# A change to a kernel

A Trainium2 kernel in raw Bass. Each change is traced through the code before it is run; then its result is given, and at the end why.

## The inputs

From the reference program:

~~~python
kernel_name = 'mk_macaron_d1_jaxref_r8_63a2c7'
_drawn_inputs = setup_inputs
def setup_inputs(seed: int=0):
    np.random.seed(seed)
    _w = jnp.asarray
    def _L0_attn_setup():
        import jax, jax.numpy as jnp
        import numpy as np
        HEADS = 16
        DIM_HEAD = 64
        key = jax.random.key(seed)
        ks = jax.random.split(key, 5)
        b, n, dim = (4, 256, 128)
        return {'x': jax.random.normal(ks[0], (b, n, dim), dtype=jnp.float32), 'Wq': jax.random.normal(ks[1], (dim, HEADS * DIM_HEAD), dtype=jnp.float32) * dim ** (-0.5), 'Wkv': jax.random.normal(ks[2], (dim, DIM_HEAD), dtype=jnp.float32) * dim ** (-0.5), 'null_kv': jax.random.normal(ks[3], (DIM_HEAD,), dtype=jnp.float32), 'Wout': jax.random.normal(ks[4], (HEADS * DIM_HEAD, dim), dtype=jnp.float32) * (HEADS * DIM_HEAD) ** (-0.5)}
    _L0_attn_in = _L0_attn_setup()
    def _L0_ffn_setup():
        import jax, jax.numpy as jnp
        import numpy as np
        N_HEADS = 16
        NUM_EXPERTS = 4
        TOP_K = 2
        D_MODEL = 128
        GATE_HID = 128
        key = jax.random.key(seed)
        ks = jax.random.split(key, 12)
        B, T, C, E = (2, 128, D_MODEL, NUM_EXPERTS)
        s = 1.0 / np.sqrt(C)
        return {'hidden_states': jax.random.normal(ks[0], (B, T, C), jnp.float32), 'Wq': jax.random.normal(ks[1], (E, C, C), jnp.float32) * s, 'bq': jnp.zeros((E, C), jnp.float32), 'Wk': jax.random.normal(ks[2], (E, C, C), jnp.float32) * s, 'bk': jnp.zeros((E, C), jnp.float32), 'Wv': jax.random.normal(ks[3], (E, C, C), jnp.float32) * s, 'bv': jnp.zeros((E, C), jnp.float32), 'Wg1': jax.random.normal(ks[4], (C, GATE_HID), jnp.float32) * s, 'bg1': jnp.zeros((GATE_HID,), jnp.float32), 'Wg2': jax.random.normal(ks[5], (GATE_HID, E), jnp.float32) / np.sqrt(GATE_HID), 'bg2': jnp.zeros((E,), jnp.float32), 'Wo': jax.random.normal(ks[6], (C, C), jnp.float32) * s, 'bo': jnp.zeros((C,), jnp.float32)}
    _L0_ffn_in = _L0_ffn_setup()
    _d = {'L0_attn_x': _L0_attn_in['x'], 'L0_attn_Wq': _L0_attn_in['Wq'], 'L0_attn_Wkv': _L0_attn_in['Wkv'], 'L0_attn_null_kv': _L0_attn_in['null_kv'], 'L0_attn_Wout': _L0_attn_in['Wout'], 'L0_ffn_Wq': _L0_ffn_in['Wq'], 'L0_ffn_bq': _L0_ffn_in['bq'], 'L0_ffn_Wk': _L0_ffn_in['Wk'], 'L0_ffn_bk': _L0_ffn_in['bk'], 'L0_ffn_Wv': _L0_ffn_in['Wv'], 'L0_ffn_bv': _L0_ffn_in['bv'], 'L0_ffn_Wg1': _L0_ffn_in['Wg1'], 'L0_ffn_bg1': _L0_ffn_in['bg1'], 'L0_ffn_Wg2': _L0_ffn_in['Wg2'], 'L0_ffn_bg2': _L0_ffn_in['bg2'], 'L0_ffn_Wo': _L0_ffn_in['Wo'], 'L0_ffn_bo': _L0_ffn_in['bo']}
    _x0 = _d['L0_attn_x']
    _d['L0_attn_x'] = jax.random.normal(jax.random.fold_in(jax.random.key(seed), 1), (2, 1024, 128), dtype=_x0.dtype)
    del _x0
    return _d
def setup_inputs(seed=0):
    import zlib
    import numpy as np
    out = dict(_drawn_inputs(seed))
    spreads = {'L0_ffn_bq': (0.0, 0.8),
     'L0_ffn_bk': (0.0, 2.0),
     'L0_ffn_bv': (0.0, 0.1),
     'L0_ffn_bg1': (0.0, 2.0),
     'L0_ffn_bg2': (0.0, 0.8),
     'L0_ffn_bo': (0.0, 0.1)}
    factors = {'L0_ffn_Wg1': 8.0}
    for name, (base, spread) in spreads.items():
        noise = np.random.default_rng([zlib.crc32(name.encode()), seed]).standard_normal(out[name].shape)
        drawn = base * np.exp(spread * noise) if base else spread * noise
        out[name] = jnp.asarray(drawn.astype(out[name].dtype))
    for name, factor in factors.items():
        out[name] = (out[name] * factor).astype(out[name].dtype)
    return out
~~~

## The kernel

This version passes the check below. Parts that the changes do not touch are left out, as marked.

~~~python
from contextlib import ExitStack
import concourse.bass as bass
from concourse import mybir
F32 = mybir.dt.float32
BF16 = mybir.dt.bfloat16
ALU = mybir.AluOpType
ACT = mybir.ActivationFunctionType
AX = mybir.AxisListType.X
P = 128
C = 128
EPS = 1e-5
def build(nc, x_in, a_wq, a_wkv, a_null, a_wout, f_wq, f_bq, f_wk, f_bk, f_wv, f_bv,
          f_wg1, f_bg1, f_wg2, f_bg2, f_wo, f_bo, out):
    B, T, _ = x_in.shape
    NT = T // P
    HALF = 512
    E = f_wq.shape[0]
    FH = 16
    FD = C // FH
# ... lines 20 to 26 stand in the diff
    KEYS = T + 1
    RING = 8
    A_LAG = 4
    MASKED = -1e30
    with ExitStack() as ctx:
        def sb(name, shape, dt=F32):
# ... lines 33 to 41 stand in the diff
        stats = sb("stats", [P, B * NT, 6])
# ... lines 43 to 56 left out
        wo_last = sb("wo_last", [P, C])
# ... lines 58 to 62 left out
        g_eq = sb("g_eq", [P, E, E])
# ... lines 64 to 71 stand in the diff
        null_sel = sb("null_sel", [P, PAIRS * AH])
# ... lines 73 to 84 left out
        def carve(shape, dt=F32):
            n = 1
            for k in shape:
                n *= k
            words = n if dt == F32 else (n + 1) // 2
            flat = arena[:, at[0]:at[0] + words]
            at[0] += words
            assert at[0] <= ARENA, at[0]
            if dt != F32:
                flat = flat.bitcast(dt)[:, 0:n]
            if len(shape) == 1:
                return flat
            names = "abcdef"[:len(shape)]
            return flat.rearrange(f"p ({' '.join(names)}) -> p {' '.join(names)}", **dict(zip(names, shape)))
# ... lines 99 to 110 left out
        kvf = carve([KEYS + 1])
        kvr = carve([KEYS + 1])
        at[0] = 0
# ... lines 114 to 121 stand in the diff
        o_unit = carve([2, HALF])
        o_last = carve([4, T // 4])
        num_last = carve([T // 4])
        den_last = carve([T // 4])
        ytmp = carve([4, C])
# ... lines 127 to 133 stand in the diff
        EXP_BANK = [0, 1, 2] * 5 + [1]
        MAX_BANK = [3, 5]
        PV_BANK = 7
        S_BANK = [3, 0]
# ... lines 138 to 141 left out
        wo_loaded = sem("wo_loaded")
# ... lines 143 to 175 left out
        const_ready = sem("const_ready")
# ... lines 177 to 196 left out
        part3_ready = sem("part3_ready")
# ... lines 198 to 211 stand in the diff
        o_ready = sem("o_ready")
        o_stored = [sem(f"o_stored_{g}") for g in range(2)]
        o_loaded = [sem(f"o_loaded_{b}") for b in range(B)]
        last_loaded = sem("last_loaded")
        last_ready = sem("last_ready")
        y_started = sem("y_started")
        den_ready = sem("den_ready")
# ... lines 219 to 223 left out
        STEPS = [(qh, hh, 4 * qh + k) for qh in range(2) for hh in range(2) for k in range(4)]
        NS = len(STEPS)
# ... lines 226 to 232 left out
        def q_uses(pg, first, h):
# ... lines 234 to 240 stand in the diff
        def _(sp):
            for b in range(B):
                sp.dma_start(x[:, b * NT:(b + 1) * NT, :], x_in[b].rearrange("(t p) c -> p t c", p=P)).then_inc(x_loaded[b], 16)
            for k, w in enumerate((f_wq, f_wk, f_wv)):
                sp.dma_start(w_experts[:, :, k, :], w.rearrange("e c d -> c e d")).then_inc(w_loaded, 16)
            sp.dma_start(w_experts[:, :, 3, :], f_bv.unsqueeze(0).broadcast_to([P, E, C])).then_inc(w_loaded, 16)
# ... lines 247 to 251 left out
            sp.dma_start(bg1[:, :], f_bg1.unsqueeze(1)).then_inc(w_loaded, 16)
# ... lines 253 to 331 stand in the diff
                    sp.wait_ge(proj_done, 2 * pg - 2)
                sp.dma_start(wq_pair[:, par, :], a_wq[:, bass.ds(pl * 2 * AD, 2 * AD)]).then_inc(wq_loaded[par], 16)
            def build_q_s(par, pg):
# ... lines 335 to 337 left out
                for hh in range(2):
                    rows = slice(hh * AD, (hh + 1) * AD)
# ... lines 340 to 342 left out
            def attention():
# ... lines 344 to 346 left out
                def body(b, pl, last):
                    for k in range(2):
                        pg = b * PAIRS + pl + k
                        if not (last and k == 1):
                            build_q_s((k + 1) % 2, pg + 1)
                        if not last:
                            nxt = pl + k + 2
                            load_wq(k, pg + 2, nxt % PAIRS if isinstance(nxt, int) else nxt)
# ... lines 355 to 369 left out
        def _(pool):
            nc.gpsimd.memset(ident[:, :], 1.0).then_inc(const_ready, 1)
            nc.gpsimd.memset(tri[:, :, :], 1.0).then_inc(const_ready, 1)
            pool.wait_ge(const_ready, 2)
            nc.gpsimd.affine_select(out=ident[:, :], in_=ident[:, :], compare_op=ALU.is_equal, fill=0.0, base=0,
# ... lines 375 to 381 stand in the diff
                pool.sem_inc(pool_waited, 1)
            nc.gpsimd.memset(causal[:, :], 0.0).then_inc(const_ready, 1)
            nc.gpsimd.tensor_copy(ident_bf[:, :], ident[:, :]).then_inc(const_ready, 1)
            nc.gpsimd.memset(null_sel[:, :], 0.0).then_inc(const_ready, 1)
            pool.wait_ge(const_ready, 8)
            nc.gpsimd.affine_select(out=causal[:, :], in_=causal[:, :], compare_op=ALU.is_ge, fill=MASKED, base=0,
                                    pattern=[[-1, P]], channel_multiplier=1).then_inc(const_ready, 1)
            pool.wait_ge(const_ready, 9)
            def split(f):
                for c in range(4):
                    k, s = c // 2, slice((c % 2) * HALF, (c % 2 + 1) * HALF)
                    pool.wait_ge(part1_ready, 4 * f + c + 1)
                    nc.gpsimd.tensor_tensor(qkr[:, k, s], qkf[:, k, s], parts[:, k, 0, s], ALU.subtract).then_inc(rest_ready, 1)
                for c in range(4):
                    k, s = c // 2, slice((c % 2) * HALF, (c % 2 + 1) * HALF)
                    pool.wait_ge(part2_ready, 4 * f + c + 1)
# ... lines 398 to 421 stand in the diff
                    pool.wait_ge(aw_loaded, 16 * 5)
                    for h in range(2):
                        nc.gpsimd.tensor_copy(null_sel[h * AD:(h + 1) * AD, h:h + (PAIRS - 1) * (AH + 2) + 1:AH + 2],
                                              null_col[h * AD:(h + 1) * AD, :].broadcast_to([AD, PAIRS])).then_inc(const_ready, 1)
                        pool.wait_ge(const_ready, 10 + h)
                for b in range(B):
                    split(ph * B + b)
                    if b == 0:
                        pool.wait_ge(part3_ready, 4 * (ph * B + 1))
                        pool.wait_ge(v_ready, 2 * (ph * B + 1))
                        for g in range(NB - 1):
                            prepare(g, ph * UNITS + g, g, ph == 0)
# ... lines 434 to 450 stand in the diff
                with pool.Fori(1, HB) as i:
                    body(i * NB, False)
                for i in range(HB, UNITS // NB):
                    body(i * NB, i == UNITS // NB - 1)
# ... lines 455 to 469 left out
            def attention():
                for h in range(2):
                    q_third(0, h)
                def body(pg, last):
                    for k in range(2):
                        for t in range(NS):
                            normalize(pg + k, t)
                            if t in Q_STEPS and not (last and k == 1):
                                q_third(pg + k + 1, Q_STEPS.index(t))
# ... lines 479 to 485 left out
        def _(act):
# ... lines 487 to 497 left out
            def hidden(f):
                act.wait_ge(hid_done, f + 1)
                nc.scalar.activation(hid[:, :], ps[:, GATE_BANK[f % 2], 0:1].to_broadcast([P, P]), ACT.Relu, bias=bg1[:, 0:1],
                                     scale=1.0 / T).then_inc(hid_ready, 1)
# ... lines 502 to 504 left out
            def split(f):
                for c in range(4):
                    k, s = c // 2, slice((c % 2) * HALF, (c % 2 + 1) * HALF)
                    act.wait_ge(qkf_ready, 4 * f + c + 1)
                    if f:
                        act.wait_ge(parts_stored, 96 * f)
                    nc.scalar.activation(parts[:, k, 0, s], qkf[:, k, s], ACT.Copy).then_inc(part1_ready, 1)
                for c in range(4):
                    k, s = c // 2, slice((c % 2) * HALF, (c % 2 + 1) * HALF)
                    act.wait_ge(rest_ready, 4 * f + c + 1)
                    nc.scalar.activation(parts[:, k, 1, s], qkr[:, k, s], ACT.Copy).then_inc(part2_ready, 1)
            def wait(semaphore, value):
                act.wait_ge(semaphore, value)
                act.sem_inc(act_waited, 1)
# ... lines 519 to 541 left out
            def a_exps(pg, t):
# ... lines 543 to 545 left out
                if t >= RING or not isinstance(pg, int) or pg >= 1:
                    before, pair = (t - RING, pg) if t >= RING else (NS + t - RING, pg - 1)
# ... lines 548 to 565 left out
            def attention():
# ... lines 567 to 584 left out
                def body(b, pl, switch, first, last):
                    for k in range(2):
                        pg = b * PAIRS + pl + k
                        turn = switch and k == 0
                        for t in range(NS):
                            if turn and t - 1 in P0_STEPS:
                                p0_evac(b - 1, P0_STEPS.index(t - 1), PV_BANK)
                            if t >= A_LAG:
                                a_evac(pg, t - A_LAG)
                            elif not (first and k == 0):
                                a_evac(pg - 1, NS + t - A_LAG)
                            if t - 1 in Q_STEPS and not (last and k == 1):
                                q_first(pg + 1, (k + 1) % 2, Q_STEPS.index(t - 1))
                            a_exps(pg, t)
                            if t - 1 in Q_STEPS and not (last and k == 1):
                                h = Q_STEPS.index(t - 1)
                                q_second(pg + 1, h, q_uses(pg, first and k == 0, h))
# ... lines 602 to 611 left out
                    p0_evac(B - 1, h, 2 + h)
# ... lines 613 to 630 stand in the diff
                    norm_std(1, 1)
# ... lines 632 to 638 left out
                if ph == 0:
# ... lines 640 to 652 stand in the diff
        @block.vector
        def _(dve):
            made = [0]
            def link(ins):
                made[0] += 1
                ins.then_inc(dve_link, 1)
                dve.wait_ge(dve_link, made[0])
# ... lines 660 to 681 left out
            def gating(f, b):
# ... lines 683 to 704 left out
                for e in range(E):
# ... lines 706 to 711 left out
                    else:
                        nc.vector.scalar_tensor_tensor(bm, be, ge, bm, ALU.mult, ALU.add)
                        ins = nc.vector.scalar_tensor_tensor(wm, we, ge, wm, ALU.mult, ALU.add)
# ... lines 715 to 718 left out
            def project(f, b):
                dve.wait_ge(mix_ready, f + 1)
                for c in range(4):
# ... lines 722 to 726 left out
                    nc.vector.tensor_scalar(qkf[:, k, s], ps[:, 2 + c, :], b_mix[:, b, k:k + 1], None, ALU.add).then_inc(qkf_ready, 1)
                for g in range(2):
                    dve.wait_ge(vproj_done, 2 * f + g + 1)
                    for t in range(4):
                        ins = nc.vector.tensor_tensor(
                            v_all[:, b * FH:(b + 1) * FH, 4 * g + t, :],
# ... lines 733 to 766 stand in the diff
                dve.wait_ge(wo_loaded, 16 * 6)
# ... lines 768 to 831 left out
            def attention():
# ... lines 833 to 837 left out
                def body(b, pl, switch, first, last):
                    for k in range(2):
                        pg = b * PAIRS + pl + k
                        turn = switch and k == 0
                        before = (b - 1, PAIRS - 1) if turn else (b, pl + k - 1)
                        for t in range(NS):
                            a_maximum(pg, t)
                            if t >= A_LAG:
                                a_evac(pg, t - A_LAG)
                            elif not (first and k == 0):
                                a_evac(pg - 1, NS + t - A_LAG)
                            if t >= 2:
                                a_recip(pg, b, pl + k, t - 2)
                            elif not (first and k == 0):
                                a_recip(pg - 1, *before, NS + t - 2)
                            if t - 1 == V0_STEPS[-1] and not (first and k == 0):
                                o_evac(pg - 1, before[1], 0)
                            if t - 1 in Q_STEPS and not (last and k == 1):
                                q_rests(pg + 1, Q_STEPS.index(t - 1))
                            if t - 1 == V1_STEPS[-1] and not (first and k == 0):
                                o_evac(pg - 1, before[1], 1)
                            if turn and t - 1 in Y_STEPS:
                                add_out(b - 1, Y_STEPS.index(t - 1), PV_BANK)
# ... lines 861 to 877 left out
            def ffn(ph):
# ... lines 879 to 881 left out
                if ph == 0:
                    gating(0, 0)
# ... lines 884 to 897 stand in the diff
                if ph == 0:
# ... lines 899 to 909 left out
        def _(pe):
# ... lines 911 to 925 left out
            def project(f, b):
# ... lines 927 to 930 left out
                for c in range(4):
                    nc.tensor.matmul(ps[:, 2 + c, :], w_mix[:, b, c // 2, :], xnT[:, b, (c % 2) * HALF:(c % 2 + 1) * HALF],
                                     start=True, stop=True).then_inc(qk_done, 1)
                for g in range(2):
                    for t in range(4):
# ... lines 936 to 987 stand in the diff
                    pe.wait_ge(on_ready[0], 2 * ph + g + 1)
# ... lines 989 to 993 left out
            def finish_1(ph):
                pe.wait_ge(on_ready[1], 2 * ph + 2)
                pe.wait_ge(x_ready, 8 * ph + 2)
                for k in range(NT):
                    ins = nc.tensor.matmul(ps[:, Y_BANK[k // 2], k % 2 * C:(k % 2 + 1) * C], num[0:P - LR, 1, k * P:(k + 1) * P],
                                           wo[0:P - LR, :], start=k % 2 == 0, stop=False, skip_group_check=True)
                ins.then_inc(y_started, 1)
            def finish_last(ph):
# ... lines 1002 to 1008 stand in the diff
# ... lines 1009 to 1028 left out
            def a_score_tile(pg, b, par, t):
# ... lines 1030 to 1036 left out
                for c0 in range(0, n, HALF):
                    c1 = min(n, c0 + HALF)
                    m0, m1 = max(c0, 1 + qt * P), c1
                    bank = S_BANK[t % 2] + c0 // HALF
# ... lines 1041 to 1057 left out
            def a_values(pg, b, qh, k0, part):
                nk = 4 * (qh + 1)
                if part == 0:
                    last = [s for s in range(NS) if STEPS[s][0] == qh][-1]
# ... lines 1062 to 1085 left out
            def attention():
# ... lines 1087 to 1098 left out
                def body(b, pl, switch, first, last):
# ... lines 1100 to 1156 left out
            def ffn(ph):
# ... lines 1158 to 1163 left out
                    project(0, 0)
# ... lines 1165 to 1183 stand in the diff
                    pe.wait_ge(xnT_ready, 2 * B + 2)
# ... lines 1185 to 1211 left out
~~~

## The check

Each version is built for the chip and then run in the instruction-level simulator with its race detector on. The run must end, and the outputs must be finite and agree with the reference within bounds. A version can fail by a data race, a semaphore race, a deadlock, NaN or inf, wrong values, a read of memory that it has not written, or a refusal by the build. The simulator fills memory that was never written with NaN and refuses most reads of bytes that still belong to an earlier tile. The race detector takes semaphore waits and drains, with what follows from them, as order. Queue order serves between TensorE's matmuls and transposes, except in the row-tile case below; on another engine it does not order a compute instruction's write after an earlier compute instruction's read, whatever the distance. It also counts as data races, when nothing orders them, two engines on one PSUM bank and 32-partition quadrant, reads included; two matmuls from different row tiles of one tiling mode into one bank and quadrant; and two Pool instructions in which different Q7 cores both read or both write the same 16 partitions, the cores being counted from each operand's start partition. A wait on an engine's compute instruction covers its earlier compute instructions. Most reads of SBUF or PSUM bytes last written under another tensor's name are refused, padding included.

## Change 1, to the kernel above

~~~diff
--- before.py
+++ after.py
@@ -20,7 +20,10 @@
     F_SCALE = float(FD) ** -0.5
     UNITS = B * FH
     NB = 4
-    SHIFT = 6
+    AHEAD = 2
+    PRODUCTS = ((0, 0), (0, 1), (0, 2), (1, 0), (1, 1), (2, 0))
+    SR = len(PRODUCTS) * FD
+    ROWS = P // 2
     AH, AD = 16, a_wkv.shape[1]
     PAIRS = AH // 2
     A_SCALE = float(AD) ** -0.5
@@ -33,9 +36,9 @@
             return ctx.enter_context(nc.sbuf_tensor(name, shape, dt))
         def sem(name):
             return ctx.enter_context(nc.semaphore(name))
-        q_parts_dram = nc.dram_tensor("q_parts_dram", [UNITS, 3, FD, T], BF16)
-        k_parts_dram = nc.dram_tensor("k_parts_dram", [UNITS, 3, FD, T], BF16)
-        o_dram = nc.dram_tensor("o_dram", [UNITS, FD, 2, 4, HALF], F32)
+        stack_dram = nc.dram_tensor("stack_dram", [UNITS, len(PRODUCTS), FD, 2, T], BF16)
+        max_dram = nc.dram_tensor("max_dram", [NB, P, 32], BF16)
+        o_dram = nc.dram_tensor("o_dram", [UNITS // 2, 4, 2, 2 * FD, HALF], F32)
         x = sb("x", [P, B * NT, C])
         xn = sb("xn", [P, NT, C])
         xnT = sb("xnT", [P, B, T])
@@ -64,8 +67,8 @@
         g_s = sb("g_s", [P, 8, E])
         gate = sb("gate", [P, B, E])
         neg_max = sb("neg_max", [P, NB, NT])
-        max_parts = sb("max_parts", [P, 32], BF16)
-        max_T = sb("max_T", [P, 32], BF16)
+        max_parts = sb("max_parts", [P, 2, 32], BF16)
+        max_T = sb("max_T", [P, 2, 32], BF16)
         wkv2 = sb("wkv2", [P, 2, AD])
         wout = sb("wout", [P, PAIRS, C])
         null_col = sb("null_col", [P, 1])
@@ -114,8 +117,7 @@
         qkf = carve([2, T])
         qkr = carve([2, T])
         at[0] = Q_S_AT
-        q_stack = carve([NB, T], BF16)
-        k_stack = carve([NB, T], BF16)
+        stack = carve([NB, 2, T], BF16)
         v_unit = carve([NB, NT, 32])
         parts = carve([2, 3, T], BF16)
         v_all = carve([UNITS, NT, FD])
@@ -127,7 +129,7 @@
         assert at[0] <= PROBS_T_AT
         at[0] = PROBS_T_AT
         probs = carve([2 * NT, HALF])
-        o_all = carve([B, 2, 2, T])
+        o_all = carve([B, 4, 2, HALF])
         num = carve([B, T])
         den = carve([B, T])
         ps = ctx.enter_context(nc.psum_tensor("ps", [P, 8, HALF], F32))
@@ -198,14 +200,15 @@
         parts_stored = sem("parts_stored")
         pool_waited = sem("pool_waited")
         stacks_loaded = [sem(f"stacks_loaded_{g}") for g in range(NB)]
-        rows_zeroed = sem("rows_zeroed")
         stacks_clear = sem("stacks_clear")
         v_unit_ready = sem("v_unit_ready")
         max_scores = sem("max_scores")
         max_read = sem("max_read")
         max_T_ready = sem("max_T_ready")
-        max_link = sem("max_link")
-        max_rows = sem("max_rows")
+        max_hi = sem("max_hi")
+        max_lo = sem("max_lo")
+        max_written = [sem(f"max_written_{g}") for g in range(NB)]
+        max_rows = [sem(f"max_rows_{g}") for g in range(NB)]
         scores_done = sem("scores_done")
         probs_ready = sem("probs_ready")
         pv_done = sem("pv_done")
@@ -234,7 +237,8 @@
             return (2 if first else 4 * pg + 1) + h
         N_USES = sum(len(v) for v in USES)
         HB = FH // NB + 1
-        LR = NB * FD
+        LR = 2 * FD
+        PAIRS_B = FH // 2
         TB = 2 * NT
         block = ctx.enter_context(nc.Block())
         @block.sync
@@ -253,79 +257,93 @@
             sp.dma_start(bg2[:, :], f_bg2.unsqueeze(0).broadcast_to([P, E])).then_inc(w_loaded, 16)
             sp.dma_start(wo[:, :], f_wo).then_inc(wo_loaded, 16)
             for k in range(4):
-                sp.dma_start(wo_last[k * LR:(k + 1) * LR, :], f_wo[P - LR:P, :]).then_inc(wo_loaded, 16)
+                sp.dma_start(wo_last[32 * k:32 * k + LR, :], f_wo[P - LR:P, :]).then_inc(wo_loaded, 16)
             sp.dma_start(bo[:, :], f_bo.unsqueeze(0).broadcast_to([P, C])).then_inc(wo_loaded, 16)
             for h in range(2):
                 sp.dma_start(wkv2[:, h, :], a_wkv).then_inc(aw_loaded, 16)
                 sp.dma_start(null_col[h * AD:(h + 1) * AD, :], a_null.unsqueeze(1)).then_inc(aw_loaded, 16)
             sp.dma_start(wout[:, :, :], a_wout.rearrange("(p q) c -> q p c", q=P)).then_inc(aw_loaded, 16)
-            sp.sem_inc(max_rows, 16)
+            for s in range(2):
+                sp.sem_inc(o_stored[s], 16)
             def store_parts(f, b):
                 for i, part_ready in enumerate((part1_ready, part2_ready, part3_ready)):
                     sp.wait_ge(part_ready, 4 * f + 4)
-                    for k, dram in enumerate((q_parts_dram, k_parts_dram)):
-                        sp.dma_start(dram.ap()[b * FH:(b + 1) * FH, i],
-                                     parts[:, k, i, :]).then_inc(parts_stored, 16)
-            def load_stacks(g, u, ul, first):
-                if not first:
-                    sp.wait_ge(scores_done, TB * u - TB * (NB - 1))
-                sp.dma_start(q_stack[0:72, g, :],
-                             q_parts_dram.ap()[bass.ds(ul, 1)].rearrange("u i d t -> u (i d) t").broadcast_to([3, 3 * FD, T])
-                             ).then_inc(stacks_loaded[g], 16)
-                for j in range(3):
-                    sp.dma_start(k_stack[24 * j:24 * j + 24, g, :],
-                                 k_parts_dram.ap()[bass.ds(ul, 1), j].broadcast_to([3, FD, T])).then_inc(stacks_loaded[g], 16)
-            def store_o(g, u, ul):
-                sp.wait_ge(o_ready, u + 1)
-                for q in range(4):
-                    sp.dma_start(o_dram.ap()[bass.ds(ul, 1), :, :, q, :].rearrange("u d k c -> (u d k) c"),
-                                 o_unit[32 * q:32 * q + 2 * FD, g % 2, :]).then_inc(o_stored[g % 2], 16)
-            def max_rows_in(g, u):
-                sp.wait_ge(max_T_ready, u + 1)
-                for part in range(2):
-                    for blk in range(4):
-                        sp.dma_start(
-                            q_stack[96 + part:97 + part, g, :].rearrange("p (t b c) -> p t b c", t=NT, b=4)[:, :, blk, :],
-                            max_T[32 * blk + NT * part:32 * blk + NT * part + NT, :]).then_inc(max_rows, 16)
+                    for p, pair in enumerate(PRODUCTS):
+                        for k in range(2):
+                            if pair[k] == i:
+                                sp.dma_start(stack_dram.ap()[b * FH:(b + 1) * FH, p, :, k, :],
+                                             parts[:, k, i, :]).then_inc(parts_stored, 16)
+            def load_stack(g, it, ul):
+                if not isinstance(it, int) or it >= 1:
+                    sp.wait_ge(scores_done, TB * NB * it + TB * g + TB - TB * NB)
+                for h in range(2):
+                    sp.dma_start(stack[h * ROWS:h * ROWS + SR, g, :, :].rearrange("p k t -> p (k t)"),
+                                 stack_dram.ap()[bass.ds(ul, 1)].rearrange("u i d k t -> (u i d) (k t)")
+                                 ).then_inc(stacks_loaded[g], 16)
+            def max_rows_out(g, it):
+                sp.wait_ge(max_T_ready, NB * it + g + 1)
+                if not isinstance(it, int) or it >= 1:
+                    sp.wait_ge(max_rows[g], 64 * it)
+                sp.dma_start(max_dram.ap()[g], max_T[:, g % 2, :]).then_inc(max_written[g], 16)
+            def max_rows_in(g, it):
+                sp.wait_ge(max_written[g], 16 * it + 16)
+                for h in range(2):
+                    for k in range(2):
+                        row, j0 = h * ROWS + SR + k, k * NT + h * NT // 2
+                        sp.dma_start(stack[row:row + 1, g, 0, h * HALF:(h + 1) * HALF].rearrange("p (t b c) -> p t b c", t=NT // 2, b=4),
+                                     max_dram.ap()[g].rearrange("(b j) c -> j b c", b=4)[j0:j0 + NT // 2].unsqueeze(0)
+                                     ).then_inc(max_rows[g], 16)
+            def store_o(s, it, pl):
+                sp.wait_ge(o_ready, 2 * it + s + 1)
+                sp.dma_start(o_dram.ap()[bass.ds(pl, 1)].rearrange("n q k r c -> (n q k r) c"),
+                             o_unit[:, s, :]).then_inc(o_stored[s], 16)
             def ffn(ph):
+                i0 = ph * UNITS // NB
                 for b in range(B):
                     store_parts(ph * B + b, b)
-                    sp.wait_ge(parts_stored, 96 * (B * ph + b + 1))
+                    sp.wait_ge(parts_stored, 16 * 2 * len(PRODUCTS) * (B * ph + b + 1))
                     if b == 0:
-                        sp.wait_ge(stacks_clear, 5 * ph + 4)
+                        sp.wait_ge(stacks_clear, 4 * ph + 3)
                         for g in range(NB):
-                            load_stacks(g, ph * UNITS + g, g, ph == 0)
-                max_rows_in(0, ph * UNITS)
-                def load_o(b, u0, u1, stored):
-                    for par in range(2):
-                        sp.wait_ge(o_stored[par], 32 * UNITS * ph + 64 * ((stored + 1 - par) // 2))
-                    sp.dma_start(o_all[(u0 - b * FH) * FD:(u1 - b * FH) * FD, b].rearrange("p k a t -> p (k a t)"),
-                                 o_dram.ap()[u0:u1].rearrange("u d k q c -> (u d) (k q c)")).then_inc(o_loaded[b], 16)
-                def body(ul, first, last):
+                            load_stack(g, i0, g)
+                max_rows_out(0, i0)
+                max_rows_in(0, i0)
+                def load_o(n):
+                    b, m = n // PAIRS_B, n % PAIRS_B
+                    sp.wait_ge(o_stored[n % 2], 16 * (i0 + n // 2 + 1) + 16)
+                    sp.dma_start(o_all[LR * m:LR * m + LR, b].rearrange("p q k c -> p (q k) c"),
+                                 o_dram.ap()[n].rearrange("q k r c -> r (q k) c")).then_inc(o_loaded[b], 16)
+                def body(i, first, last):
                     for g in range(NB):
-                        u = ph * UNITS + ul + g
+                        after = (i0 + i + 1, 0) if g == NB - 1 else (i0 + i, g + 1)
+                        if not (first and g == 0) and not (last and g > 0):
+                            load_stack((g - 1) % NB, i0 + i + (1 if g else 0), i * NB + (g + NB - 1))
                         if not (last and g == NB - 1):
-                            max_rows_in((g + 1) % NB, u + 1)
-                        if isinstance(ul, int) and ul == HB * NB and g == 0:
-                            load_o(0, 0, FH, ul - 1)
-                        if last and g == 1:
-                            load_o(1, FH, UNITS - NB, ul)
-                        if not (first and g == 0):
-                            store_o((g - 1) % NB, u - 1, ul + g - 1)
-                        if not last:
-                            load_stacks(g, u + NB, ul + g + NB, False)
+                            max_rows_out(after[1], after[0])
+                        if g == 0 and not first:
+                            store_o(1, i0 + i - 1, i * 2 - 1)
+                        if g == 2:
+                            store_o(0, i0 + i, i * 2)
+                        if not (last and g == NB - 1):
+                            max_rows_in(after[1], after[0])
+                        if isinstance(i, int) and i == HB - 1 and g < 2:
+                            for n in range(g * PAIRS_B // 2, (g + 1) * PAIRS_B // 2):
+                                load_o(n)
+                        if isinstance(i, int) and i > HB - 1 and g == 1:
+                            load_o(2 * i - 1)
+                        if isinstance(i, int) and i >= HB - 1 and g == 3:
+                            load_o(2 * i)
                 body(0, True, False)
-                with sp.Fori(1, HB) as i:
-                    body(i * NB, False, False)
-                for i in range(HB, UNITS // NB):
-                    body(i * NB, False, i == UNITS // NB - 1)
-                store_o(NB - 1, (ph + 1) * UNITS - 1, UNITS - 1)
-                for par in range(2):
-                    sp.wait_ge(o_stored[par], 32 * UNITS * (ph + 1))
+                with sp.Fori(1, HB - 1) as i:
+                    body(i, False, False)
+                for i in range(HB - 1, UNITS // NB):
+                    body(i, False, i == UNITS // NB - 1)
+                store_o(1, i0 + UNITS // NB - 1, UNITS // 2 - 1)
+                sp.wait_ge(o_stored[1], 16 * (i0 + UNITS // NB) + 16)
                 for k in range(4):
                     s = slice((k % 2) * (T // 4), (k % 2 + 1) * (T // 4))
-                    sp.dma_start(o_last[k * LR:(k + 1) * LR, :, :],
-                                 o_dram.ap()[UNITS - NB:UNITS].rearrange("u d k q c -> (u d) (k q) c")[:, k // 2::2, s]
+                    sp.dma_start(o_last[32 * k:32 * k + LR, :, :],
+                                 o_dram.ap()[UNITS // 2 - 1, k // 2 * 2:k // 2 * 2 + 2].rearrange("a k r c -> r (a k) c")[:, :, s]
                                  ).then_inc(last_loaded, 16)
             def load_wq(par, pg, pl):
                 if not isinstance(pg, int) or pg >= 2:
@@ -375,7 +393,7 @@
                                     pattern=[[-1, P]], channel_multiplier=1).then_inc(const_ready, 1)
             nc.gpsimd.affine_select(out=tri[:, :, :], in_=tri[:, :, :], compare_op=ALU.is_ge, fill=0.0, base=-1,
                                     pattern=[[1, E], [-1, E]], channel_multiplier=0).then_inc(const_ready, 1)
-            nc.gpsimd.memset(max_parts[:, :], 0.0).then_inc(const_ready, 1)
+            nc.gpsimd.memset(max_parts[:, :, :], 0.0).then_inc(const_ready, 1)
             pool.wait_ge(const_ready, 5)
             def wait(semaphore, value):
                 pool.wait_ge(semaphore, value)
@@ -398,24 +416,32 @@
                     nc.gpsimd.tensor_tensor(parts[:, k, 2, s], qkr[:, k, s], parts[:, k, 1, s], ALU.subtract).then_inc(part3_ready, 1)
             def prepare(g, u, ul, first):
                 if not first:
-                    wait(scores_done, TB * u - TB * (NB - 1))
                     wait(pv_done, NT // 2 * u - NT // 2 * (NB - 1))
-                nc.gpsimd.memset(q_stack[96:98, g, :], 0.0).then_inc(rows_zeroed, 1)
-                wait(rows_zeroed, u + 1)
-                nc.gpsimd.tensor_copy(v_unit[:, g, :, 0:2 * FD:2],
+                c0 = g % 2 * FD
+                nc.gpsimd.tensor_copy(v_unit[:, g, :, c0:c0 + FD],
                                       v_all[:, bass.ds(ul, 1), :, :].rearrange("p u k d -> p (u k) d")).then_inc(v_unit_ready, 1)
                 wait(v_unit_ready, u + 1)
+            def max_split(g, u):
+                wait(max_read, 2 + NT * u + NT)
+                if not isinstance(u, int) or u >= 2:
+                    wait(max_T_ready, u - 1)
+                hi, lo = max_parts[:, g % 2, 0:NT], max_parts[:, g % 2, NT:2 * NT]
+                nc.gpsimd.tensor_copy(hi, neg_max[:, g, :]).then_inc(max_hi, 1)
+                wait(max_hi, u + 1)
+                nc.gpsimd.tensor_tensor(lo, neg_max[:, g, :], hi, ALU.subtract).then_inc(max_lo, 1)
+                wait(max_lo, u + 1)
             def clear_stacks(ph):
                 if ph:
                     pool.wait_ge(a_scores, NS * PAIRS * B)
-                nc.gpsimd.memset(q_stack[:, :, :], 0.0).then_inc(stacks_clear, 1)
-                nc.gpsimd.memset(k_stack[:, :, :], 0.0).then_inc(stacks_clear, 1)
+                nc.gpsimd.memset(stack[:, :, 1, :], 1.0).then_inc(stacks_clear, 1)
                 nc.gpsimd.memset(v_unit[:, :, :, :], 0.0).then_inc(stacks_clear, 1)
-                pool.wait_ge(stacks_clear, 5 * ph + 3)
-                nc.gpsimd.memset(k_stack[96:98, :, :], 1.0).then_inc(stacks_clear, 1)
-                pool.wait_ge(stacks_clear, 5 * ph + 4)
-                nc.gpsimd.memset(v_unit[:, :, :, 1:2 * FD:2], 1.0).then_inc(stacks_clear, 1)
-                pool.wait_ge(stacks_clear, 5 * ph + 5)
+                nc.gpsimd.memset(o_last[:, :, :], 1.0).then_inc(stacks_clear, 1)
+                pool.wait_ge(stacks_clear, 4 * ph + 3)
+                for g in range(NB):
+                    c0 = 2 * FD + g % 2 * FD
+                    ins = nc.gpsimd.memset(v_unit[:, g, :, c0:c0 + FD], 1.0)
+                ins.then_inc(stacks_clear, 1)
+                pool.wait_ge(stacks_clear, 4 * ph + 4)
             def ffn(ph):
                 clear_stacks(ph)
                 if ph == 0:
@@ -434,17 +460,21 @@
                 pool.wait_ge(part3_ready, 4 * B * (ph + 1))
                 pool.wait_ge(v_ready, 2 * B * (ph + 1))
                 def sums():
-                    pool.wait_ge(o_loaded[0], 16 * (ph + 1))
+                    pool.wait_ge(o_loaded[0], 16 * PAIRS_B * (ph + 1))
                     for g in range(2):
                         s = slice(g * HALF, (g + 1) * HALF)
                         for kind, total in ((1, den), (0, num)):
-                            nc.gpsimd.tensor_tensor(total[:, 0, s], o_all[:, 0, kind, 0, s], o_all[:, 0, kind, 1, s],
+                            nc.gpsimd.tensor_tensor(total[:, 0, s], o_all[:, 0, 2 * g, kind, :], o_all[:, 0, 2 * g + 1, kind, :],
                                                     ALU.add).then_inc(den_ready, 1)
                     pool.wait_ge(den_ready, 4 * (ph + 1))
+                max_split(0, ph * UNITS)
                 def body(ul, last):
                     for g in range(NB):
+                        if not (last and g == NB - 1):
+                            max_split((g + 1) % NB, ph * UNITS + ul + g + 1)
                         if not last or g == 0:
-                            prepare((g - 1) % NB, ph * UNITS + ul + g - 1 + NB, ul + g - 1 + NB, False)
+                            prepare((g - 1) % NB, ph * UNITS + ul + g - 1 + NB, ul + g - 1 + NB,
+                                    ph == 0 and isinstance(ul, int) and ul + g == 0)
                         if isinstance(ul, int) and ul == HB * NB and g == 1:
                             sums()
                 body(0, False)
@@ -613,18 +643,21 @@
                 hidden(B)
                 gate_exp(B)
                 split(B)
-            def evacuate(g, u):
-                act.wait_ge(pv_done, NT // 2 * u + NT // 2)
-                act.wait_ge(o_stored[g % 2], 32 * (u - g % 2))
-                nc.scalar.activation(o_unit[:, g % 2, :], ps[:, PV_BANK, :], ACT.Copy).then_inc(o_ready, 1)
-            def exps(g, u, first):
+            def evacuate(s, it):
+                act.wait_ge(pv_done, NT // 2 * NB * it + NT // 2 * (2 * s + 2))
+                act.wait_ge(o_stored[s], 16 * it + 16)
+                nc.scalar.activation(o_unit[:, s, :], ps[:, PV_BANK, :], ACT.Copy).then_inc(o_ready, 1)
+            def exps(g, it, first):
+                u = NB * it + g
                 for t in range(TB):
                     act.wait_ge(scores_done, TB * u + t + 1)
                     if t % 4 == 0 and not first:
                         act.wait_ge(pv_done, NT // 2 * u - NT // 2 + t // 4 + 1)
                     nc.scalar.activation(probs[:, t, :], ps[:, EXP_BANK[t], :], ACT.Exp, scale=F_SCALE).then_inc(probs_ready, 1)
-                    if t == 4 and not first:
-                        evacuate((g - 1) % NB, u - 1)
+                    if t == 4 and g == 0 and not first:
+                        evacuate(1, it - 1)
+                    if t == 4 and g == 2:
+                        evacuate(0, it)
             def ffn(ph):
                 if ph == 0:
                     norm_std(0, 0)
@@ -640,13 +673,14 @@
                     split(0)
                 gate_exp(ph * B + 1)
                 split(ph * B + 1)
-                def body(ul, first):
+                i0 = ph * UNITS // NB
+                def body(it, first):
                     for g in range(NB):
-                        exps(g, ph * UNITS + ul + g, first and g == 0)
-                body(0, True)
+                        exps(g, it, first and g == 0)
+                body(i0, True)
                 with act.Fori(1, UNITS // NB) as i:
-                    body(i * NB, False)
-                evacuate(NB - 1, ph * UNITS + UNITS - 1)
+                    body(i + i0, False)
+                evacuate(1, i0 + UNITS // NB - 1)
             ffn(0)
             attention()
             ffn(1)
@@ -733,34 +767,37 @@
                             ps[:, 6 + g, t * C:(t + 1) * C].rearrange("p (h d) -> p h d", d=FD),
                             w_mix[:, b, 3, :].rearrange("p (h d) -> p h d", d=FD), ALU.add)
                     ins.then_inc(v_ready, 1)
-            def maxima(g, u):
+            def max_transpose(g, it):
+                dve.wait_ge(max_lo, NB * it + g + 1)
+                if g >= 2:
+                    dve.wait_ge(max_written[g - 2], 16 * it + 16)
+                elif not isinstance(it, int) or it >= 1:
+                    dve.wait_ge(max_written[g + 2], 16 * it)
+                nc.vector.transpose(max_T[:, g % 2, :], max_parts[:, g % 2, :]).then_inc(max_T_ready, 1)
+            def maxima(g, it, first):
+                u = NB * it + g
                 for t in range(NT):
                     dve.wait_ge(max_scores, NT * u + t + 1)
                     bank = MAX_BANK[t % 2]
                     nc.vector.tensor_reduce(neg_max[:, g, t:t + 1], ps[:, bank:bank + 2, :].rearrange("p a b -> p (a b)"), AX,
                                             ALU.max, negate=True).then_inc(max_read, 1)
-                dve.wait_ge(max_read, 2 + NT * u + NT)
-                nc.vector.tensor_copy(max_parts[:, 0:NT], neg_max[:, g, :]).then_inc(max_link, 1)
-                dve.wait_ge(max_link, 2 * u + 1)
-                nc.vector.tensor_tensor(max_parts[:, NT:2 * NT], neg_max[:, g, :], max_parts[:, 0:NT], ALU.subtract).then_inc(max_link, 1)
-                dve.wait_ge(max_link, 2 * u + 2)
-                dve.wait_ge(max_rows, 128 * u + 16)
-                nc.vector.transpose(max_T[:, :], max_parts[:, :]).then_inc(max_T_ready, 1)
+                    if t == 1 and not first:
+                        max_transpose((g - 1) % NB, it if g else it - 1)
             def recip_0(ph, g):
                 dve.wait_ge(den_ready, 4 * (ph + 1))
                 s = slice(g * HALF, (g + 1) * HALF)
                 nc.vector.reciprocal(den[:, 0, s], den[:, 0, s]).then_inc(den_rec, 1)
             def normalize_1(ph, g):
-                dve.wait_ge(o_loaded[1], 16 * (ph + 1))
+                dve.wait_ge(o_loaded[1], 16 * (PAIRS_B - 1) * (ph + 1))
                 s, r = slice(g * HALF, (g + 1) * HALF), slice(0, P - LR)
-                link(nc.vector.tensor_tensor(den[r, 1, s], o_all[r, 1, 1, 0, s], o_all[r, 1, 1, 1, s], ALU.add))
-                nc.vector.tensor_tensor(num[r, 1, s], o_all[r, 1, 0, 0, s], o_all[r, 1, 0, 1, s], ALU.add)
+                link(nc.vector.tensor_tensor(den[r, 1, s], o_all[r, 1, 2 * g, 1, :], o_all[r, 1, 2 * g + 1, 1, :], ALU.add))
+                nc.vector.tensor_tensor(num[r, 1, s], o_all[r, 1, 2 * g, 0, :], o_all[r, 1, 2 * g + 1, 0, :], ALU.add)
                 link(nc.vector.reciprocal(den[r, 1, s], den[r, 1, s]))
                 nc.vector.tensor_tensor(num[r, 1, s], num[r, 1, s], den[r, 1, s], ALU.mult).then_inc(on_ready[1], 1)
             def normalize_last(ph):
                 dve.wait_ge(last_loaded, 64 * (ph + 1))
-                link(nc.vector.tensor_tensor(den_last[:, :], o_last[:, 2, :], o_last[:, 3, :], ALU.add))
-                nc.vector.tensor_tensor(num_last[:, :], o_last[:, 0, :], o_last[:, 1, :], ALU.add)
+                link(nc.vector.tensor_tensor(den_last[:, :], o_last[:, 1, :], o_last[:, 3, :], ALU.add))
+                nc.vector.tensor_tensor(num_last[:, :], o_last[:, 0, :], o_last[:, 2, :], ALU.add)
                 link(nc.vector.reciprocal(den_last[:, :], den_last[:, :]))
                 nc.vector.tensor_tensor(num_last[:, :], num_last[:, :], den_last[:, :], ALU.mult).then_inc(last_ready, 1)
             def finish(f, b):
@@ -884,14 +921,18 @@
                     project(0, 0)
                 gating(ph * B + 1, 1)
                 project(ph * B + 1, 1)
-                with dve.Fori(0, HB) as i:
+                i0 = ph * UNITS // NB
+                for g in range(NB):
+                    maxima(g, i0, g == 0)
+                with dve.Fori(1, HB) as i:
                     for g in range(NB):
-                        maxima(g, ph * UNITS + i * NB + g)
+                        maxima(g, i + i0, False)
                 for i in range(HB, UNITS // NB):
                     for g in range(NB):
-                        maxima(g, ph * UNITS + i * NB + g)
+                        maxima(g, i0 + i, False)
                     if i < HB + 2:
                         recip_0(ph, i - HB)
+                max_transpose(NB - 1, i0 + UNITS // NB - 1)
                 for g in range(2):
                     normalize_1(ph, g)
                 finish(ph * B, 0)
@@ -936,52 +977,54 @@
                         ins = nc.tensor.matmul(ps[:, 6 + g, t * C:(t + 1) * C], xnT[:, b, (4 * g + t) * P:(4 * g + t + 1) * P],
                                                w_mix[:, b, 2, :], start=True, stop=True)
                     ins.then_inc(vproj_done, 1)
-            def max_tile(g, u, t):
+            def max_tile(g, it, t):
+                u = NB * it + g
                 if t == 0:
-                    pe.wait_ge(stacks_loaded[g], 64 // NB * (u - g) + 64)
-                    pe.wait_ge(rows_zeroed, u + 1)
+                    pe.wait_ge(stacks_loaded[g], 32 * it + 32)
                 pe.wait_ge(max_read, NT * u + t + 1)
                 bank = MAX_BANK[t % 2]
-                for h in range(2):
-                    ins = nc.tensor.matmul(ps[:, bank + h, :], q_stack[:, g, t * P:(t + 1) * P],
-                                           k_stack[:, g, h * HALF:(h + 1) * HALF], start=True, stop=True)
+                for h in (1, 0):
+                    rows = slice(h * ROWS, h * ROWS + SR)
+                    ins = nc.tensor.matmul(ps[:, bank + h, :], stack[rows, g, 0, t * P:(t + 1) * P],
+                                           stack[rows, g, 1, h * HALF:(h + 1) * HALF], start=True, stop=True)
                 ins.then_inc(max_scores, 1)
-            def score_tile(g, u, kt, h):
+            def score_tile(g, it, kt, h):
+                u = NB * it + g
                 if kt == 0 and h == 0:
-                    pe.wait_ge(max_rows, 128 * u + 128 + 16)
+                    pe.wait_ge(max_rows[g], 64 * it + 64)
                 t = 2 * kt + h
+                rows = slice(h * ROWS, h * ROWS + SR + 2)
                 bank = EXP_BANK[t]
                 before = max([s for s in range(t) if EXP_BANK[s] == bank] + [max(s for s in range(TB) if EXP_BANK[s] == bank) - TB
                                                                              if t < 3 else -TB])
                 pe.wait_ge(probs_ready, TB + TB * u + before + 1)
-                ins = nc.tensor.matmul(ps[:, bank, :], k_stack[:, g, kt * P:(kt + 1) * P],
-                                       q_stack[:, g, h * HALF:(h + 1) * HALF], start=True, stop=True)
+                ins = nc.tensor.matmul(ps[:, bank, :], stack[rows, g, 1, kt * P:(kt + 1) * P],
+                                       stack[rows, g, 0, h * HALF:(h + 1) * HALF], start=True, stop=True)
                 ins.then_inc(scores_done, 1)
-            def values(g, u, j):
+            def values(g, it, j):
+                u = NB * it + g
                 if j == 0:
                     pe.wait_ge(v_unit_ready, u + 1)
-                    pe.wait_ge(o_ready, u)
+                    if g % 2 == 0 and not (isinstance(it, int) and 2 * it + g // 2 == 0):
+                        pe.wait_ge(o_ready, 2 * it + g // 2)
                 pe.wait_ge(probs_ready, TB + TB * u + 4 * j + 4)
                 for t in range(4 * j, 4 * j + 4):
-                    col = 32 * (t % 4)
+                    col = 32 * (t % 2 * 2 + t // 2 % 2)
                     ins = nc.tensor.matmul(ps[col:col + 32, PV_BANK, :], v_unit[:, g, t // 2, :], probs[:, t, :],
-                                           start=j == 0, stop=j == NT // 2 - 1)
+                                           start=j == 0 and g % 2 == 0, stop=j == NT // 2 - 1 and g % 2 == 1)
                 ins.then_inc(pv_done, 1)
-            LAG = 2
-            def unit(g, u, first, ahead):
+            def unit(g, it, first, ahead):
                 for kt in range(NT):
-                    score_tile(g, u, kt, 0)
-                    if kt < NT - SHIFT and ahead > 0:
-                        max_tile((g + 1) % NB, u + 1, SHIFT + kt)
-                    elif kt >= NT - SHIFT and ahead > 1:
-                        max_tile((g + 2) % NB, u + 2, kt - (NT - SHIFT))
-                    score_tile(g, u, kt, 1)
+                    score_tile(g, it, kt, 0)
+                    if ahead:
+                        max_tile((g + AHEAD) % NB, it + (g + AHEAD) // NB, kt)
+                    score_tile(g, it, kt, 1)
                     if kt % 2 == 1:
                         j = kt // 2 - 1
                         if j >= 0:
-                            values(g, u, j)
+                            values(g, it, j)
                         elif not first:
-                            values((g - 1) % NB, u - 1, NT // 2 - 1)
+                            values((g - 1) % NB, it if g else it - 1, NT // 2 - 1)
             def finish_0(ph):
                 pe.wait_ge(wo_loaded, 16 * 6)
                 for g in range(2):
@@ -1002,7 +1045,7 @@
                 pe.wait_ge(y_started, ph + 1)
                 pe.wait_ge(last_ready, ph + 1)
                 for k in range(NT):
-                    r = slice(k // 2 * LR, (k // 2 + 1) * LR)
+                    r = slice(k // 2 * 32, k // 2 * 32 + LR)
                     ins = nc.tensor.matmul(ps[:, Y_BANK[k // 2], k % 2 * C:(k % 2 + 1) * C], num_last[r, (k % 2) * P:(k % 2 + 1) * P],
                                            wo_last[r, :], start=False, stop=k % 2 == 1, skip_group_check=True)
                     if k % 4 == 3:
@@ -1165,19 +1208,18 @@
                 project(ph * B + 1, 1)
                 pe.wait_ge(qkf_ready, 4 * B * (ph + 1))
                 pe.wait_ge(v_ready, 2 * B * (ph + 1))
-                u0 = ph * UNITS
-                for t in range(NT):
-                    max_tile(0, u0, t)
-                for t in range(SHIFT):
-                    max_tile(1, u0 + 1, t)
+                i0, last = ph * UNITS // NB, (ph + 1) * UNITS // NB - 1
+                for g in range(AHEAD):
+                    for t in range(NT):
+                        max_tile(g, i0, t)
                 for g in range(NB):
-                    unit(g, u0 + g, g == 0, NB)
+                    unit(g, i0, g == 0, True)
                 with pe.Fori(1, UNITS // NB - 1) as i:
                     for g in range(NB):
-                        unit(g, i * NB + (u0 + g), False, NB)
+                        unit(g, i + i0, False, True)
                 for g in range(NB):
-                    unit(g, u0 + UNITS - NB + g, False, NB - 1 - g)
-                values(NB - 1, u0 + UNITS - 1, NT // 2 - 1)
+                    unit(g, last, False, g + AHEAD < NB)
+                values(NB - 1, last, NT // 2 - 1)
                 finish_0(ph)
                 if ph == 0:
                     norm_T(B, 0, 5)
~~~

### Trace

**Step 1. The diff in order.**
- Constants: `SHIFT` goes; `AHEAD = 2`, six `PRODUCTS`, `SR = 48`, `ROWS = 64` arrive.
- DRAM: `stack_dram`, `max_dram` and a pairwise `o_dram` replace the two part tensors and the per-unit `o_dram`.
- SBUF: `max_parts` and `max_T` get two slots; `stack` replaces `q_stack` and `k_stack`; `o_all` is reshaped.
- Semaphores: `rows_zeroed` and `max_link` go; `max_hi`, `max_lo`, `max_written[g]`, `max_rows[g]` arrive.
- SP: `store_parts` issues one DMA per product side; stacks load in two halves; maxima go through DRAM; outputs are stored per pair.
- Pool: `max_split`, new clears, new `v_unit` columns, new `sums` indices.
- ACT: evacuation once per pair. The printed ACT `split` has no hunk.
- DVE: `max_transpose` lags one unit; `normalize_*` is re-indexed.
- PE: two row halves, maxima two units ahead, PV groups spanning two units, K = 16 in `finish_last`.

**Step 2. Sizes.** T = 1024, NT = 8, UNITS = 32, TB = 16, HB = 5, PAIRS_B = 8, LR = 16. `stack` has 4*2*1024 bf16, the sum of the two old stacks. `o_all` has 4*2*512 = 4096 words per batch, as 2*2*1024 had. The arena does not grow.

**Step 3. Are the operands initialised?** `memset(stack[:, :, 1, :], 1.0)` covers every key row; the loads overwrite rows 0–47 and 64–111, so key rows 48, 49, 112, 113 stay 1. `max_tile` reads only the 48 loaded rows. `score_tile` for half h reads query rows h*64+48 and +49 only in columns of half h, exactly what `max_rows_in` writes. `max_parts` columns 16–31 come from its memset. The padding rows of `o_last` come from its memset, and `wo_last` is read only at 32k..32k+15, which are loaded.

**Step 4. Row tiles against banks.** The maxima use banks 3 and 5 for h = 0, 4 and 6 for h = 1, so each bank always sees one row tile. Scores t = 0 (rows 0) and t = 3 (rows 64) share bank 0, but t = 3 waits on `probs_ready` for t = 0's exp. The Trainium skill's PSUM page makes row tiles in one bank a software duty; that wait performs it.

**Step 5. PV groups.** For j = 0, col runs 0, 64, 32, 96, so each quadrant gets one start, on even g only. Odd g accumulates; zero columns separate the two units. The row index is q*32 + k*16 + r with q = 2h + parity. `sums` adds q = 2g and 2g+1. `o_last` index is 2a + kind, so numerators are 0, 2 and denominators 1, 3. The algebra holds.

**Step 6. Max chain, could it deadlock?** For unit n, Pool step n-1 runs `max_split(n)`, DVE transposes it at t = 1 of maxima n+1 (PE unit n-1), and SP body n-1 sends it out and in. Pool's earlier `prepare(n+1)` waits only for values of units up to n-3. `max_rows_in` sits behind `store_o`, whose `o_ready` comes at exp t = 4 of the unit then running. First trip: `max_split(0)` needs `max_read` 10, reached with the eight prologue tiles of unit 0 plus the initial 2. Last trip: the final `max_transpose(3, i0 + 7)` feeds unit 31. No cycle.

**Step 7. Slots.** Transpose u waits for `max_written` of u-2: g = 2 uses `max_written[0]` at 16*it+16, g = 0 uses `max_written[2]` at 16*it. Pool waits `max_T_ready` u-1 before refilling `max_parts`. `neg_max[g]` is rewritten at u+4, after DVE has already waited for `max_lo` u+1. These are ordered.

**Step 8. Output counts.** `o_stored[s]` starts at 16 and gains 16 per pair. At i = 4 `load_o` takes n = 0..7 and then 8; later trips take 9..14 in turn. That gives 8 and 7 loads, matching `16 * PAIRS_B` and `16 * (PAIRS_B - 1)`. `stacks_loaded[g]` gains 32 and `max_rows[g]` 64 per trip, as awaited.

**Step 9. Every wait on `parts_stored`.** The stores of one f are now: part 0 matches three q sides and three k sides, six DMAs; part 1 matches two and two, four; part 2 matches one and one, two. Twelve DMAs add 192, and SP waits `16 * 2 * len(PRODUCTS) * (B * ph + b + 1)`, which is 192 for f = 0. The other waiter is in ACT's `split`, printed and untouched:
`if f: act.wait_ge(parts_stored, 96 * f)`.
Under the old code six DMAs made 96, the complete set. For f = 1 it now asks for 96 of 192. Which DMAs may still be reading `parts` when it passes?

At best the six part-0 stores are finished. The four reads of `parts[:, k, 1, :]` and the two of `parts[:, k, 2, :]` need not be. The same ACT function then writes `parts[:, k, 1, s]` for f = 1 after `rest_ready`, and Pool writes `parts[:, k, 2, s]` after `part2_ready`.

**Step 10. Does anything else order them?** `rest_ready` comes from Pool, which waits `part1_ready` from ACT; that carries only ACT's 96. Pool's `prepare` between the two splits, with first true in ph 0, waits on its own `v_unit_ready`. SP's 192 wait guards only the stack loads, consumed by PE after both projections. Some lines of DVE's `project` are left out, so an ordering hidden there cannot be excluded; no printed line supplies one. Timing gives little comfort: the last part-2 stores are issued only when Pool finishes split 0, and the DMA page gives about 2 µs fixed cost per transfer.

**Step 11. Is even part 0 safe?** SP issues the part-1 stores after `part2_ready`, without waiting for the part-0 stores. The DMA page warns that an intermediate semaphore value does not say which bytes have landed, so 96 can mix increments from both groups. That makes the wait ambiguous too, a semaphore race in its own right. The short count recurs at f = 3: 288 of the needed 576.

**Step 12. Forecast.** The layout, the indices and the new max pipeline hold. The stale count in ACT's `split` leaves f = 0's DMA reads of `parts` unordered with f = 1's writes. The part-1 and part-2 overwrites are uncovered whichever six stores meet the wait, so a data race on `parts` ranks first; the ambiguous 96 is the close alternative.

Verdict before the run: it fails with a data race (chance of passing: 6 in 100).

### Result

The version failed with a semaphore race.

~~~text
SemaphoreRace: Activation (I-2572) waits for semaphore $161 parts_stored >= 96, which can be met by SP (I-78) (incremented it to 16), SP (I-79) (incremented it to 32), SP (I-80) (incremented it to 48), SP (I-81) (incremented it to 64), SP (I-82) (incremented it to 80), SP (I-83) (incremented it to 96) and also by SP (I-85) (incremented it to 112), SP (I-86) (incremented it to 128), SP (I-87) (incremented it to 144), SP (I-88) (incremented it to 160), SP (I-90) (incremented it to 176), SP (I-91) (incremented it to 192): on hardware the wait may pass after either.
~~~

## Trying a fix

Steps 9 and 11 found it: ACT's `96 * f` on `parts_stored` is half of the 192 that twelve stores now add, so I-78 to I-83 or I-85 to I-91 can meet I-2572. The wait must demand the complete set, `16 * 2 * len(PRODUCTS)` per f.

~~~diff
--- before.py
+++ after.py
@@ -538,5 +538,5 @@
                     act.wait_ge(qkf_ready, 4 * f + c + 1)
                     if f:
-                        act.wait_ge(parts_stored, 96 * f)
+                        act.wait_ge(parts_stored, 16 * 2 * len(PRODUCTS) * f)
                     nc.scalar.activation(parts[:, k, 0, s], qkf[:, k, s], ACT.Copy).then_inc(part1_ready, 1)
                 for c in range(4):
~~~

At f = 1 all twelve stores are counted, and the next ones need `part1_ready` from behind this wait, so neither ambiguity nor an unordered overwrite of `parts` remains. SP issues all twelve before any wait that needs f = 1, so no deadlock arises. The remaining risk is a second fault further on, such as the new `o_last` memset in the shared arena when ph = 1, whose attention neighbours are partly left out. Chance of passing: 73 in 100.

The patched version failed with a data race.

~~~text
RaceCondition: Single-core race (core 0)
WRITE(arena) without proper synchronization with prior op READ(arena) which is PE instruction #4926, but this WRITE is only synchronized with PE instructions through #4912.
Prior Instruction I-13795 :  PE Matmult wait:S[evac_dve]>=189 out=[dt.float32@ps_set+2560:[[4096, 128], [1, 128]]] in=[dt.float32@ident_set:[[128, 128], [1, 128]], dt.float32@arena_set+16921:[[40512, 128], [1, 128]]] start_tensor_calc=True stop_tensor_calc=True is_transpose=True tile_size=(128, 128) tile_position=(0, 0) 
Current Instruction I-2080 :  PL Memset out=[dt.float32@arena_set+16900:[[40512, 128], [1, 1024]]] mode=Const constant=1065353216  update:S[stacks_clear]++1
~~~

### A second try, on top of the first

The wait on `parts_stored` is cured: its message is gone and the run reaches ph = 1, where a fault that it hid shows. I-2080, Pool's new memset of `o_last`, writes 1024 arena words from 16900. PE's transpose I-13795 reads 128 words from 16921, likely an attention buffer in the shared arena. Pool is synchronized with PE only through #4912, while this read is #4926, so values work after the last scores is uncovered. Change 1 added the memset. It has to come after attention on every engine. The waits before `def sums():` supply that: `v_ready` needs ph 1's projections on PE and DVE, `part3_ready` needs ACT's split. Waiting at the clear instead would hold up the stacks. Moving it renumbers the `stacks_clear` counts.

~~~diff
--- before.py
+++ after.py
@@ -436,11 +436,10 @@
                 nc.gpsimd.memset(stack[:, :, 1, :], 1.0).then_inc(stacks_clear, 1)
                 nc.gpsimd.memset(v_unit[:, :, :, :], 0.0).then_inc(stacks_clear, 1)
-                nc.gpsimd.memset(o_last[:, :, :], 1.0).then_inc(stacks_clear, 1)
-                pool.wait_ge(stacks_clear, 4 * ph + 3)
+                pool.wait_ge(stacks_clear, 4 * ph + 2)
                 for g in range(NB):
                     c0 = 2 * FD + g % 2 * FD
                     ins = nc.gpsimd.memset(v_unit[:, g, :, c0:c0 + FD], 1.0)
                 ins.then_inc(stacks_clear, 1)
-                pool.wait_ge(stacks_clear, 4 * ph + 4)
+                pool.wait_ge(stacks_clear, 4 * ph + 3)
             def ffn(ph):
                 clear_stacks(ph)
@@ -460,4 +459,6 @@
                 pool.wait_ge(part3_ready, 4 * B * (ph + 1))
                 pool.wait_ge(v_ready, 2 * B * (ph + 1))
+                nc.gpsimd.memset(o_last[:, :, :], 1.0).then_inc(stacks_clear, 1)
+                pool.wait_ge(stacks_clear, 4 * ph + 4)
                 def sums():
                     pool.wait_ge(o_loaded[0], 16 * PAIRS_B * (ph + 1))
~~~

The memset now follows PE's attention through `vproj_done` and `v_ready`. SP's wait for `4 * ph + 3` counts the three stack and value clears, and the fourth increment follows them. The final loads of `o_last` stay behind the memset through the last `v_unit_ready`, `pv_done`, `o_ready` and `o_stored`. The count per ph stays four. The remaining risk is a further fault in ph 1 that the race stopped short of. Chance of passing: 83 in 100.

The patched version passed the check.

The run confirms both repairs: the full `parts_stored` count, and ph 1's clear of `o_last` placed after attention, which runs between `ffn(0)` and `ffn(1)`. The patched version was not run on a chip. It cures both faults and gives up only the early clear. "It has to come after attention" holds for a clear repeated in ph 1. Another place to mend is that repetition: `finish_last` reads no padding row, so clearing in ph 0 alone may do, though `normalize_last` would then read there whatever attention left. "Values work" was a guess: the message shows a transpose, and the lines that issue it, like attention's buffers in the arena, are left out.

## Why change 1 failed

The first rule concerns a wait for at least a count. An increment that it did not count is safe if ordered after the wait or after the increments counted. The part-1 and part-2 stores of f = 0 are ordered after neither. In the earlier kernel 96 was the full total, and the next stores needed `part1_ready` from behind the wait.

The second rule is that a write on one engine needs a wait covering another engine's earlier read of the same bytes. A wait on `a_scores` covers PE only up to the last score it counts. Before the change Pool had no memset of `o_last`; the printed code filled it by SP's loads at the end of each `ffn`.

A chip could be harmed too by the short count: the Trainium skill's DMA page says an intermediate semaphore value does not tell which bytes have landed, and ACT and Pool then overwrite `parts` while stores of it may be reading. That corruption was not run.

The trace in hindsight. Steps 9 to 11 reached the first cause; the wrong move is Step 12, "a data race on `parts` ranks first". Step 11 had already written that 96 "can mix increments from both groups", which is a semaphore race at the wait itself. That wait comes before every overwrite it guards. It was assumed without checking that an overwrite would be reported before the ambiguous wait.

Step 9's "At best the six part-0 stores are finished" is too firm beside Step 11, since 96 may include later stores. Step 12's "The part-1 and part-2 overwrites are uncovered whichever six stores meet the wait" is false: if the four part-1 and two part-2 stores meet it, those overwrites are covered.

Step 3 closed `o_last` on its memset alone, and neither it nor Step 8 tested that memset's repetition in ph 1, where the arena has just served attention. The second run shows that as a data race. Step 12's "The layout, the indices and the new max pipeline hold" left it out; the check to make was which engines' reads the `a_scores` wait in `clear_stacks` covers. The patched version moves the memset behind `v_ready`.

To carry over. When a change alters how many DMAs increment a semaphore, recount every wait on it, in other engines' untouched code too; a wait for part of the total that later DMAs, not ordered after the earlier ones, can also meet is a semaphore race before it is a data race. When a change adds a clear of shared memory inside a repeated phase, check that the waits before it, directly or through a chain, cover every engine's last use of those bytes from the phase before.
